# A change to a kernel

A Trainium2 kernel in raw Bass. Each change is traced through the code before it is run; then its result is given, and at the end why.

## The inputs

The reference program's inputs, by name, type and shape:

~~~text
L0_attn_x: float32 [4, 1024, 256]
L0_attn_in_proj_w: float32 [2176, 256]
L0_attn_conv_w: float32 [1024, 1, 4]
L0_attn_conv_b: float32 [1024]
L0_attn_A_param: float32 [16, 64, 64]
L0_attn_ln_w: float32 [1024]
L0_attn_ln_b: float32 [1024]
L0_attn_out_proj_w: float32 [256, 1024]
L0_ffn_router_weight: float32 [16, 256]
L0_ffn_e_bias: float32 [16]
L0_ffn_gate_w: float32 [16, 128, 256]
L0_ffn_up_w: float32 [16, 128, 256]
L0_ffn_down_w: float32 [16, 256, 128]
L0_ffn_sh_gate_w: float32 [256, 256]
L0_ffn_sh_up_w: float32 [256, 256]
L0_ffn_sh_down_w: float32 [256, 256]
~~~

## The kernel

This version passes the check below. Parts that the changes do not touch are left out, as marked.

~~~python
from contextlib import ExitStack
import concourse.bass as bass
from concourse import mybir
P = 128
D = 256
KT = D // P
TOK = 4096
TILE = 512
SUB = TILE // P
NT = TOK // TILE
E = 16
SH = 2
NU = SH + E
GROUPS = 4
EPG = E // GROUPS
NB = TOK // P
GT = (2, 4, 2)
NG = len(GT)
TILE0 = [sum(GT[0:g]) for g in range(NG)]
GB = [SUB * n for n in GT]
GMAX = max(GB)
NP = NB // 2
PAIR0 = [2 * t for t in TILE0]
RP = [(4 * n + E) // 4 * 2 for n in GB]
XG_OF = (0, 1, 0)
XQ = 4
YO = 4
GBUF = 4
PIECES_W = [(0, SH), (SH, SH + 6), (SH + 6, SH + 11), (SH + 11, NU)]
NORMALIZE_AT = {("route", 2): 2, ("both", 4): 3, ("both", 6): 4, ("both", 7): 5, ("shared", 8): 6, ("shared", 9): 7}
LATE = (10, 11)
PER = 6
WORDS = [(2 * n + PER - 1) // PER for n in RP]
ROUND = 8388608.0
SENTINEL = -3.0e38
TAKEN = -2.0e38
LN_EPS = 1e-5
DI = 1024
CT = DI // P
NST = 64
HALF = P // 2
TAPS = 4
BATCH = 4
PAIRS = DI // 2
COL_Z, COL_BC, COL_CB = DI, 2 * DI, 2 * DI + P
NCOL = 2 * DI + 2 * P
MAX_RATE = 1.25
# ... lines 48 to 51 left out
ALU = mybir.AluOpType
ACT = mybir.ActivationFunctionType
AX = mybir.AxisListType
def pairs_of_tiles(eng, body):
    for par in range(2):
        body(par, par)
    with eng.Fori(1, NT // 2) as i:
        for par in range(2):
            body(i * 2 + par, par)
def combine_at(g, b):
    return (16 + 2 * b) if g == 0 else (3 + 7 * b // 4)
# ... lines 63 to 82 left out
UNITS_OF = {"route": 0, "both": SH, "shared": SH, "routed": 1}
EVENTS = list(ffn_events())
OUTPUTS = [(kind, n) for kind, n in EVENTS if kind != "route"]
def ffn_block(nc, ctx, whole, consts, label, src, dst, scratch, w, shared_sems, nth):
    ident, upper, ones_m = consts["ident"], consts["upper"], consts["ones"]
    def sb(name, shape, dt=F32):
        return ctx.enter_context(nc.sbuf_tensor(f"{label}_{name}", shape, dt))
    def psum(name, shape):
        return ctx.enter_context(nc.psum_tensor(f"{label}_{name}", shape, F32))
    def sem(name):
        if name not in shared_sems:
            shared_sems[name] = whole.enter_context(nc.semaphore(f"ffn_{name}"))
        return shared_sems[name]
    def sems(name, n):
        return [sem(f"{name}{i}") for i in range(n)]
    xT_ps = psum("xT_ps", [P, 2, TILE])
    gu_ps = psum("gu_ps", [P, 2, TILE])
    hT_ps = psum("hT_ps", [P, 2, TILE])
    y_ps = psum("y_ps", [P, 2, TILE])
    wgu = sb("wgu", [P, NU, KT, 2 * P])
    wd = sb("wd", [P, NU, D])
    wr = sb("wr", [P, KT, E])
    xn = sb("xn", [P, NB, D])
    xin = sb("xin", [P, NT, SUB, D])
    xq = sb("xq", [P, XQ, SUB, D])
    gbuf = sb("gbuf", [P, GBUF, 4, D])
    yo = sb("yo", [P, YO, TILE])
    xT = sb("xT", [P, 2, TILE])
    sg = sb("sg", [P, 2, 2 * P])
    h = sb("h", [P, 2, 2 * P])
    hT = sb("hT", [P, 2, 2 * P])
    blank = gbuf[:, 0]
    bias = sb("bias", [P, E])
    later = sb("later", [P, GROUPS])
    half_neg = sb("half_neg", [P, SUB])
    bn = sb("bn", [P, SUB, 6])
    mv = sb("mv", [P, NT, SUB, 2])
    var = sb("var", [P, NT, SUB])
    rstd = sb("rstd", [P, NT, SUB])
    nbias = sb("nbias", [P, NT, SUB])
# ... lines 123 to 162 left out
    logits_in_psum = sem("logits_in_psum")
    logits_copied = sem("logits_copied")
    score_ready = sem("score_ready")
    mask_ready = sem("mask_ready")
# ... lines 167 to 169 left out
    weights_ready = sem("weights_ready")
    e_ready = sem("e_ready")
    words_in_psum = sem("words_in_psum")
    words_ready = sem("words_ready")
    scattered = sems("scattered", NG)
    gu_ready = sem("gu_ready")
    silu_done = sem("silu_done")
    h_ready = sem("h_ready")
    hT_in_psum = sem("hT_in_psum")
    hT_ready = sem("hT_ready")
    y_in_psum = sem("y_in_psum")
    part_out = sem("part_out")
    y_out = sem("y_out")
    yo_stored = sems("yo_stored", YO)
    gathered = sems("gathered", GBUF)
    combined = sem("combined")
    stored = sem("stored")
    chain = sem("chain")
    xg = [scratch["xg"][XG_OF[g]] for g in range(NG)]
# ... lines 189 to 192 left out
    yg_v = [a.rearrange("(q p s) d -> q p s d", p=P, s=SUB) for a in yg]
    at_event = {e: k for k, e in enumerate(EVENTS)}
    ROUTES = [(k, n) for k, (kind, n) in enumerate(EVENTS) if kind in ("route", "both")]
    COUNT_AT = [("both", 4), ("shared", 0), ("routed", (0, 5))]
    PACK_AT = [("both", 6), ("routed", (0, 1)), ("routed", (0, 9))]
    fresh = nth == 0
    def group_of_pair(r):
        return max(g for g in range(NG) if PAIR0[g] <= r)
    def routed_before(g):
        return sum(RP[0:g])
    def quad_no(g, q):
        return routed_before(g) // 2 + q
    def outputs_before(kinds, yy):
        return sum(kind in kinds for kind, _ in OUTPUTS[0:yy])
    def unit_table():
        j = yy = 0
        table = []
        for k, (kind, n) in enumerate(EVENTS):
            for u in range(UNITS_OF[kind]):
                table.append((kind, n, u, yy))
                j += 1
            yy += kind != "route"
        return table
    UNITS = unit_table()
    def done_at(j):
        if j < 2:
            return None
        kind, n, u, yy = UNITS[j - 2]
        return (kind, n, yy) if u == UNITS_OF[kind] - 1 else None
    block = ctx.enter_context(nc.Block())
    @block.sync
    def _(sp):
        def load_weights(piece):
            a, b = PIECES_W[piece]
            sp.dma_start(wgu[:, a:b].rearrange("p n k c -> p n (k c)"), w["gate_up"][:, a:b, :]).then_inc(w_in[piece], 16)
            sp.dma_start(wd[:, a:b, :], w["down"][:, a:b, :]).then_inc(w_in[piece], 16)
        def fill(g):
            for q in range(RP[g] // 2):
                sp.dma_start(xg_v[g][q], blank).then_inc(filled[g], 16)
        def load_quad(g, q):
            load = quad_no(g, q)
            if q == 0:
                sp.wait_ge(scattered[g], 16 * 4 * GB[g] * (nth + 1))
            if load >= XQ:
                old = load - XQ
                og = max(i for i in range(NG) if quad_no(i, 0) <= old)
                sp.wait_ge(xT_in_psum, at_event["routed", (og, 2 * (old - quad_no(og, 0)) + 1)] + 1)
            sp.dma_start(xq[:, load % XQ], xg_v[g][q]).then_inc(q_in[load % XQ], 16)
        def store_y(g, i):
            n = routed_before(g) + i
            sp.wait_ge(y_out, n + 1)
            sp.dma_start(yg_v[g][i // 2][:, 2 * (i % 2):2 * (i % 2) + 2, :],
                         yo[:, n % YO, :].rearrange("p (s d) -> p s d", s=2)).then_inc(yo_stored[n % YO], 16)
        def store_tile(t):
            sp.wait_ge(combined, SUB * (t + 1))
            if 2 * t + 1 in LATE:
                sp.wait_ge(part_out, outputs_before(("both", "shared"), [m for _, m in OUTPUTS].index(2 * t + 1)) + 1)
            sp.dma_start(dst_v[t], xin[:, t]).then_inc(stored, 16)
        sp.dma_start(wr[:], w["router"]).then_inc(small_in, 16)
# ... lines 252 to 288 left out
    def _(pool):
        G = nc.gpsimd
# ... lines 291 to 300 left out
        def rstd_of(t):
            pool.wait_ge(var_ready, t + 1)
            G.tensor_tensor(rstd[:, t], var[:, t], half_neg[:], ALU.pow).then_inc(rstd_ready, 1)
        def scatter(g, b):
            for k in range(4):
                G.indirect_dma_start(xg[g], bass.IndirectOffsetOnAxis(ap=rows[g][:, b, k:k + 1], axis=0),
                                     xn[:, SUB * TILE0[g] + b, :], None, bounds_check=2 * RP[g] * P - 1,
                                     oob_is_err=False).then_inc(scattered[g], 16)
        def scatter_group(g):
            pool.wait_ge(rows_ready, g + 1)
            if fresh and g < 2:
                pool.wait_ge(filled[g], 16 * (RP[g] // 2))
            if XG_OF[g] != g:
                pool.wait_ge(xT_in_psum, at_event["routed", (XG_OF[g], RP[XG_OF[g]] - 1)] + 1)
            for b in range(GB[g]):
                scatter(g, b)
                if g == 0 and b in (1, 2, 4, 6):
                    rstd_of(4 if b == 1 else 4 + b // 2)
# ... lines 319 to 340 left out
    def _(act):
        A = nc.scalar
        def normalize(t):
            act.wait_ge(x_in[t], 16)
            act.wait_ge(nbias_ready, t + 1)
            for s in range(SUB):
                A.activation(xn[:, t * SUB + s, :], xin[:, t, s, :], ACT.Identity, bias=nbias[:, t, s:s + 1],
                             scale=rstd[:, t, s:s + 1]).then_inc(xn_ready, 1)
        def take_xT(k):
            act.wait_ge(xT_in_psum, k + 1)
            A.copy(xT[:, k % 2], xT_ps[:, k % 2]).then_inc(xT_ready, 1)
        def copy_logits(r, k):
            g = group_of_pair(r)
            act.wait_ge(logits_in_psum, r + 1)
            if g == 2 and r == PAIR0[2]:
                act.wait_ge(weights_ready, 1)
            a = 2 * (r - PAIR0[g]) * E
            A.copy(score_of[g % 2][:, a:a + 2 * E], xT_ps[:, k % 2, 0:2 * E]).then_inc(logits_copied, 1)
        def squash(g):
            act.wait_ge(logits_copied, PAIR0[g] + 2 * GT[g])
            part = score_of[g % 2][:, 0:GB[g] * E]
            A.activation(part, part, ACT.Sigmoid).then_inc(score_ready, 1)
        def silu(j):
            act.wait_ge(gu_ready, j + 1)
            A.activation(sg[:, j % 2, :].rearrange("p (s i) -> p s i", s=2),
                         gu_ps[:, j % 2].rearrange("p (s c) -> p s c", s=2)[:, :, 0:P], ACT.Silu).then_inc(silu_done, 1)
        def take_y(g, i, yy):
            n = routed_before(g) + i
            act.wait_ge(y_in_psum, yy + 1)
            if n >= YO:
                act.wait_ge(yo_stored[n % YO], 16 * (n // YO))
            A.copy(yo[:, n % YO, :], y_ps[:, yy % 2]).then_inc(y_out, 1)
        normalize(0)
        take_xT(0)
        normalize(1)
        j = 0
        for k, (kind, n) in enumerate(EVENTS):
            if k + 1 < len(EVENTS):
                take_xT(k + 1)
            if kind in ("route", "both"):
                copy_logits(n, k)
                for g in range(NG):
# ... lines 383 to 392 left out
    def _(dve):
        V = nc.vector
        links = [0]
        def link(ins):
            links[0] += 1
            ins.then_inc(chain, 1)
            dve.wait_ge(chain, links[0])
        def new_chain():
            dve.sem_clear(chain)
            links[0] = 0
        def statistics(t):
            new_chain()
            dve.wait_ge(x_in[t], 16)
            for s in range(SUB):
                link(V.bn_stats(bn[:, s, :], xin[:, t, s, :]))
            for s in range(SUB):
                link(V.bn_aggr(mv[:, t, s, :], bn[:, s, :]))
            V.tensor_scalar(var[:, t], mv[:, t, :, 1], LN_EPS, None, ALU.add).then_inc(var_ready, 1)
        def shift_of(t):
            dve.wait_ge(rstd_ready, t + 1)
            V.scalar_tensor_tensor(out=nbias[:, t], in0=mv[:, t, :, 0], scalar=-1.0, in1=rstd[:, t],
                                   op0=ALU.mult, op1=ALU.mult).then_inc(nbias_ready, 1)
        def by_block(tile, g, c):
            return tile[:, 0:GB[g] * c].rearrange("p (s c) -> p s c", c=c)
        def by_group(tile, g):
            return tile[:, 0:GB[g] * E].rearrange("p (s g c) -> p s g c", g=GROUPS, c=EPG)
        def pair_of(tile, g):
            return tile[:, 0:GB[g] * GROUPS * 2].rearrange("p (s g c) -> p s g c", g=GROUPS, c=2)
# ... lines 421 to 448 left out
        def route_top_experts(g):
            new_chain()
            seek, found, top8 = by_block(seek_of, g, E + 4), by_block(found_of, g, E + 4), by_block(top8_of, g, 8)
            for s in range(GB[g]):
                ins = V.max(top8[:, s, :], seek[:, s, :])
            link(ins)
            link(V.memset(top8[:, :, 4:8], SENTINEL))
            for s in range(GB[g]):
                ins = V.match_replace(found[:, s, :], top8[:, s, :], seek[:, s, :], TAKEN)
            link(ins)
            V.tensor_tensor(by_block(mask_of, g, E), found[:, :, 0:E], seek[:, :, 0:E],
                            ALU.not_equal).then_inc(mask_ready, 1)
        def copy_counts(g, k):
            dve.wait_ge(counts_in_psum, g + 1)
            V.tensor_copy(counts_of[:, 0:2 * GB[g] * E], xT_ps[:, k % 2, 0:2 * GB[g] * E]).then_inc(counts_copied, 1)
            dve.wait_ge(counts_copied, g + 1)
# ... lines 465 to 497 left out
        def name_tiles(g):
            new_chain()
            if g:
                dve.wait_ge(words_ready, g)
            link(V.tensor_tensor(tiles[:, 3], tiles[:, 1], consts["row_no"][:, 0:1].broadcast_to([P, E]), ALU.is_le))
            link(V.tensor_reduce(e_of[:], tiles[:, 3], AX.X, ALU.add))
            V.tensor_scalar(e_of[:], e_of[:], float(E - 1), None, ALU.min).then_inc(e_ready, 1)
        def copy_words(g, k):
            dve.wait_ge(words_in_psum, g + 1)
            V.tensor_copy(words[g][:], xT_ps[0:1, k % 2, 0:WORDS[g]]).then_inc(words_ready, 1)
        def route_weights(g):
            new_chain()
            wt, tsum = by_block(wt_of, g, E), tsum_of[:, 0:GB[g]]
            link(V.tensor_tensor(wt, by_block(mask_of, g, E), by_block(score_of[g % 2], g, E), ALU.mult))
            link(V.tensor_reduce(tsum, wt, AX.X, ALU.add))
            link(V.tensor_scalar(tsum, tsum, 1e-20, None, ALU.add))
            link(V.reciprocal(tsum, tsum))
            link(V.tensor_scalar(tsum, tsum, 1.25, None, ALU.mult))
            V.tensor_tensor(wt, wt, tsum.unsqueeze(2).broadcast_to([P, GB[g], E]), ALU.mult).then_inc(weights_ready, 1)
            dve.wait_ge(weights_ready, g + 1)
        def order_weights(g, ks):
            new_chain()
            same, slot, s8 = by_block(tot_of, g, E), by_block(sc_of, g, E), by_block(s8_of, g, 8)
            for k in ks:
                link(V.tensor_tensor(same, slot, s8[:, :, k:k + 1].broadcast_to([P, GB[g], E]), ALU.is_equal))
                link(V.tensor_tensor(same, same, by_block(wt_of, g, E), ALU.mult))
                link(V.tensor_reduce(w4[g][:, :, k], same, AX.X, ALU.add))
        def gate(j):
            dve.wait_ge(silu_done, j + 1)
            V.tensor_tensor(h[:, j % 2, :].rearrange("p (s i) -> p s i", s=2),
                            gu_ps[:, j % 2].rearrange("p (s c) -> p s c", s=2)[:, :, P:2 * P],
                            sg[:, j % 2, :].rearrange("p (s i) -> p s i", s=2), ALU.mult).then_inc(h_ready, 1)
        def take_hT(j):
            dve.wait_ge(hT_in_psum, j + 1)
            V.tensor_copy(hT[:, j % 2], hT_ps[:, j % 2, 0:2 * P]).then_inc(hT_ready, 1)
        def take_part(r, yy):
            dve.wait_ge(y_in_psum, yy + 1)
            if r in LATE:
                dve.wait_ge(combined, 2 * r + 2)
            part = xin[:, r // 2, 2 * (r % 2):2 * (r % 2) + 2, :].rearrange("p s d -> p (s d)")
            V.scalar_tensor_tensor(out=part, in0=y_ps[:, yy % 2], scalar=0.5, in1=part,
                                   op0=ALU.mult, op1=ALU.add).then_inc(part_out, 1)
        def combine(g, b):
            n = SUB * TILE0[g] + b
            r = n // 2
            new_chain()
            if r not in LATE:
                dve.wait_ge(part_out, outputs_before(("both", "shared"), [m for _, m in OUTPUTS].index(r)) + 1)
            dve.wait_ge(gathered[n % GBUF], 64 * (nth * NB // GBUF + n // GBUF + 1))
            for k in range(4):
                ins = V.scalar_tensor_tensor(out=xin[:, n // SUB, n % SUB, :], in0=gbuf[:, n % GBUF, k, :],
                                             scalar=w4[g][:, b, k:k + 1], in1=xin[:, n // SUB, n % SUB, :],
                                             op0=ALU.mult, op1=ALU.add)
                if k < 3:
                    link(ins)
            ins.then_inc(combined, 1)
        def route_piece(g, i):
            if i == 0:
                route_group_sums(g)
            if i == 1:
                route_group_ranks(g)
            if i == 2:
                route_top_experts(g)
            if i == 5:
                place_bases(g)
            if i == 6:
                place_rows(g)
            if i == 7:
                name_tiles(g)
                route_weights(g)
            if i == 8:
                order_weights(g, (0, 1))
            if i == 9:
                order_weights(g, (2, 3))
# ... lines 572 to 582 left out
        shift_of(2)
        j = 0
        for k, (kind, n) in enumerate(EVENTS):
            if (kind, n) == ("route", 3):
                shift_of(3)
                for i in range(3):
                    route_piece(0, i)
            for u in range(UNITS_OF[kind]):
                gate(j)
                if j >= 1:
                    take_hT(j - 1)
                if done_at(j) and done_at(j)[0] != "routed":
                    take_part(*done_at(j)[1:])
                j += 1
            for g in range(NG):
                if (kind, n) == COUNT_AT[g]:
                    copy_counts(g, k)
                if (kind, n) == PACK_AT[g]:
                    copy_words(g, k)
            if (kind, n) == ("both", 4):
                route_piece(0, 5)
                route_piece(0, 6)
                statistics(4)
            if (kind, n) == ("both", 5):
                statistics(5)
                route_piece(0, 7)
                shift_of(4)
            if (kind, n) == ("both", 6):
                route_piece(0, 8)
                statistics(6)
# ... lines 613 to 632 left out
            if (kind, n) == ("routed", (0, 0)):
                route_piece(1, 9)
            if kind == "routed" and n[0] == 0 and n[1] > 0:
                route_piece(2, n[1] - 1)
            if kind == "routed" and n[0] > 0:
                for b in range(GB[n[0] - 1]):
                    if combine_at(n[0] - 1, b) == n[1]:
# ... lines 640 to 643 left out
            if (kind, n) == ("shared", 13):
                combine(1, 14)
                combine(1, 15)
            if (kind, n) == ("shared", 10):
                combine(2, 0)
                combine(2, 1)
            if (kind, n) == ("shared", 11):
                combine(2, 2)
                combine(2, 3)
        take_hT(j - 1)
        take_part(LATE[-1], len(OUTPUTS) - 1)
        for b in range(4, GB[2]):
            combine(2, b)
    @block.tensor
    def _(pe):
        T = nc.tensor
        def turn_x(k):
            kind, n = EVENTS[k]
            if kind == "routed":
                load = quad_no(n[0], n[1] // 2)
                pe.wait_ge(q_in[load % XQ], 16 * (load // XQ + 1))
                of = [xq[:, load % XQ, 2 * (n[1] % 2) + s, :] for s in range(2)]
            else:
                pe.wait_ge(xn_ready, SUB * (n // 2 + 1))
                of = [xn[:, 2 * n + s, :] for s in range(2)]
            if k >= 2 and EVENTS[k - 2][0] in ("route", "both"):
                pe.wait_ge(logits_copied, EVENTS[k - 2][1] + 1)
            for g in range(NG):
                if k >= 2 and EVENTS[k - 2] == COUNT_AT[g]:
                    pe.wait_ge(counts_copied, g + 1)
                if k >= 2 and EVENTS[k - 2] == PACK_AT[g]:
                    pe.wait_ge(words_ready, g + 1)
            for s in range(2):
                for d in range(KT):
                    c = (s * KT + d) * P
                    last = T.transpose(xT_ps[:, k % 2, c:c + P], of[s][:, d * P:(d + 1) * P], ident[:])
            last.then_inc(xT_in_psum, 1)
        def x_of(k, s, d):
            c = (s * KT + d) * P
            return xT[:, k % 2, c:c + P]
        def router(k, r):
            pe.wait_ge(xT_ready, k + 1)
            for s in range(2):
                for d in range(KT):
                    last = T.matmul(xT_ps[:, k % 2, s * E:(s + 1) * E], x_of(k, s, d), wr[:, d, :],
                                    start=(d == 0), stop=(d == KT - 1))
            last.then_inc(logits_in_psum, 1)
        def weight(of, e):
            if isinstance(e, int):
                return of[:, e, :]
            return of[:, bass.ds(e + SH, 1), :].rearrange("p o c -> p (o c)")
        def gate_up(j, k, experts):
            pe.wait_ge(xT_ready, k + 1)
            for s in range(2):
                for d in range(KT):
                    last = T.matmul(gu_ps[:, j % 2, s * 2 * P:(s + 1) * 2 * P], x_of(k, s, d),
                                    weight(wgu[:, :, d, :], experts[s]), start=(d == 0), stop=(d == KT - 1))
            last.then_inc(gu_ready, 1)
        def turn_h(j):
            pe.wait_ge(h_ready, j + 1)
            for s in range(2):
                last = T.transpose(hT_ps[:, j % 2, s * P:(s + 1) * P], h[:, j % 2, s * P:(s + 1) * P], ident[:])
            last.then_inc(hT_in_psum, 1)
        def down(j, yy, experts):
            pe.wait_ge(hT_ready, j + 1)
            if yy >= 2:
                if OUTPUTS[yy - 2][0] == "routed":
                    pe.wait_ge(y_out, outputs_before(("routed",), yy - 1))
                else:
                    pe.wait_ge(part_out, outputs_before(("both", "shared"), yy - 1))
            kind = UNITS[j][0]
            units = [j] if kind == "routed" else [j - 1, j]
            for s in range(2):
                for i in units:
                    last = T.matmul(y_ps[:, yy % 2, s * D:(s + 1) * D], hT[:, i % 2, s * P:(s + 1) * P],
                                    weight(wd, experts[i][s]), start=(i == units[0]), stop=(i == units[-1]))
            last.then_inc(y_in_psum, 1)
        def count(g, k):
            pe.wait_ge(mask_ready, g + 1)
            pe.wait_ge(logits_copied, PAIR0[g] + 2 * GT[g])
            m, n = mask_of[:, 0:GB[g] * E], GB[g] * E
            T.matmul(xT_ps[:, k % 2, 0:n], upper[:], m, start=True, stop=True)
            T.matmul(xT_ps[:, k % 2, n:2 * n], ones_m[:], m, start=True, stop=True).then_inc(counts_in_psum, 1)
        def pack(g, k):
            pe.wait_ge(e_ready, g + 1)
            T.matmul(xT_ps[0:1, k % 2, 0:WORDS[g]], e_of[:], consts["nibble"][:, 0:WORDS[g]],
                     start=True, stop=True).then_inc(words_in_psum, 1)
        def load_word(g, q):
            return pe.value_load(words[g][0:1, q:q + 1], min_val=0, max_val=(1 << 4 * PER) - 1)
        pe.wait_ge(consts["ready"], consts["count"])
        pe.wait_ge(small_in, 32)
        turn_x(0)
        j = 0
        experts, word = {}, {}
        for k, (kind, n) in enumerate(EVENTS):
            if k + 1 < len(EVENTS):
                turn_x(k + 1)
            if kind in ("route", "both"):
                router(k, n)
            if kind == "routed" and n == (0, 0):
                for piece in range(1, len(PIECES_W)):
                    pe.wait_ge(w_in[piece], 32)
            for u in range(UNITS_OF[kind]):
                if j == 0:
                    pe.wait_ge(w_in[0], 32)
                if kind == "routed":
                    g, i = n
                    if i == 0:
                        pe.wait_ge(words_ready, g + 1)
                        word[g, 0] = load_word(g, 0)
                    ex = [(word[g, (2 * i + s) // PER] >> (4 * ((2 * i + s) % PER))) & 15 for s in range(2)]
                else:
                    ex = [u, u]
                gate_up(j, k, ex)
                experts[j] = ex
                if kind == "routed" and (2 * n[1] + 2) % PER == 0 and n[1] + 1 < RP[n[0]]:
                    word[n[0], (2 * n[1] + 2) // PER] = load_word(n[0], (2 * n[1] + 2) // PER)
                if done_at(j):
                    down(j - 2, done_at(j)[2], experts)
                if j >= 1:
                    turn_h(j - 1)
                j += 1
            for g in range(NG):
                if (kind, n) == COUNT_AT[g]:
                    count(g, k)
                if (kind, n) == PACK_AT[g]:
                    pack(g, k)
        turn_h(j - 1)
        down(j - 1, len(OUTPUTS) - 1, experts)
def attn_block(nc, ctx, whole, consts, label, src, dst, scratch, w, used):
    ident = consts["ident"]
    def sb(name, shape, dt=F32):
        return ctx.enter_context(nc.sbuf_tensor(f"{label}_{name}", shape, dt))
    def psum(name, shape):
        return ctx.enter_context(nc.psum_tensor(f"{label}_{name}", shape, F32))
    def sem(name):
        return whole.enter_context(nc.semaphore(f"{label}_{name}"))
    mm_ps = psum("mm_ps", [P, 2, TILE])
    xu_ps = psum("xu_ps", [P, 2, TILE])
    zy_ps = psum("zy_ps", [P, 2, TILE])
    y_ps = psum("y_ps", [P, 2, TILE])
    xs = sb("xs", [P, 2, CT, TILE])
    win_hi = sb("win_hi", [P, KT, NCOL], F32R)
    win_lo = sb("win_lo", [P, KT, NCOL], F32R)
    wout = sb("wout", [P, CT, 2, D], F32R)
    taps = sb("taps", [P, CT, TAPS])
# ... lines 790 to 825 left out
    S = sb("S", [P, DI])
# ... lines 827 to 850 left out
    def after(eng, name, count):
        if not isinstance(count, int) or count > 0:
            eng.wait_ge(s[name], count)
    def settle(eng):
        eng.wait_ge(s["init_p"], INIT_P)
    src_v = src.rearrange("(s p) d -> p s d", p=P)
    dst_v = dst.rearrange("(s p) d -> p s d", p=P)
    HALF_COL = NCOL // 2
    PIECES = [(HALF_COL, NCOL), (0, HALF_COL)]
# ... lines 860 to 864 left out
    INIT_P = 15
# ... lines 866 to 868 left out
        def load_x(t):
            if isinstance(t, int):
                if t:
                    sp.wait_ge(s["ln_read"], t)
                sp.dma_start(x_ln[:], src_v[:, t * SUB:(t + 1) * SUB, :]).then_inc(s["x_in"], 16)
            else:
                at = sp.snap((t % NT) * SUB)
                sp.wait_ge(s["ln_read"], t)
                sp.dma_start(x_ln[:], src_v[:, bass.ds(at, SUB), :]).then_inc(s["x_in"], 16)
# ... lines 878 to 895 left out
        def tile_of(v, t):
            if isinstance(t, int):
                return v[:, t * SUB:(t + 1) * SUB, :]
            return v[:, bass.ds(sp.snap(t * SUB), SUB), :]
        def keep_bc(t, par):
            settle(sp)
            with sp.If(general == 1):
                sp.wait_ge(s["bc_copied"], 2 * (t + 1))
                sp.dma_start(bcg[par], bc[:]).then_inc(s["gbc_out"], 16)
        keep_bc(0, 0)
        def store(t):
            settle(sp)
            to = tile_of(dst_v, t)
            sp.wait_ge(s["out_added"], SUB * (t + 1))
            sp.dma_start(to, x_res[:]).then_inc(s["stored"], 16)
        def load_res(t):
            settle(sp)
            of = tile_of(src_v, t)
            after(sp, "stored", 16 * t)
            sp.dma_start(x_res[:], of).then_inc(s["res_in"], 16)
# ... lines 916 to 950 left out
    def _(pool):
        links = [0]
        def link(ins):
            links[0] += 1
            ins.then_inc(s["pchain"], 1)
            pool.wait_ge(s["pchain"], links[0])
        def new_chain():
            pool.sem_clear(s["pchain"])
            links[0] = 0
        G = nc.gpsimd
        made = [0]
        def make(ins):
            made[0] += 1
            ins.then_inc(s["init_p"], 1)
            pool.wait_ge(s["init_p"], made[0])
# ... lines 966 to 986 left out
        def rstd_of(t):
            pool.wait_ge(s["var_ready"], t + 1)
            G.tensor_tensor(rstd[:], var[:], half_neg[:], ALU.pow).then_inc(s["rstd_ready"], 1)
        def scale_bc(t, par, parts=range(3)):
            pool.wait_ge(s["bc_copied"], 2 * (t + 1))
            for i in parts:
                k, n = ((0, P), (1, P), (0, HALF))[i]
                G.tensor_tensor(g[0:n, i, :].rearrange("p (q t) -> p q t", q=SUB),
                                bc[0:n, k, :].rearrange("p (q t) -> p q t", q=SUB),
                                tab[0:n, i, :].unsqueeze(1).broadcast_to([n, SUB, P]), ALU.mult).then_inc(s["g_ready"], 1)
        def rest_of_m(t, par):
            pool.wait_ge(s["m_hi_ready"], t + 1)
            G.tensor_tensor(m_lo[:, par], m_full[:], m_hi[:, par].bitcast(F32), ALU.subtract).then_inc(s["m_lo_ready"], 1)
# ... lines 1000 to 1014 left out
        pool.wait_ge(s["init_a"], 1)
        G.tensor_scalar(rate[:], rate[:], -1.0, -MAX_RATE, ALU.mult, ALU.max).then_inc(s["rate_ready"], 1)
        rstd_of(0)
        a, b = PIECES[1]
# ... lines 1019 to 1060 left out
    def _(act):
        A = nc.scalar
# ... lines 1063 to 1079 left out
        def round_xT(t, par):
            act.wait_ge(s["xT_in_psum"], t + 1)
            A.copy(xT_hi[:, par], mm_ps[:]).then_inc(s["xT_hi_ready"], 1)
        def copy_bc(t, par, i):
            act.wait_ge(s["bc_in_psum"], 2 * t + i + 1)
            after(act, "g_ready", 3 * t)
            A.copy(bc[:, i, :], mm_ps[:, i, :]).then_inc(s["bc_copied"], 1)
        def round_g(t, par):
            act.wait_ge(s["g_ready"], 3 * (t + 1))
            A.copy(g1_hi[:, par, :], g[:, 0, :]).then_inc(s["g_hi_ready"], 1)
            A.copy(g23_hi[:, 0, :], g[:, 1, :]).then_inc(s["g_hi_ready"], 1)
            A.copy(g23_hi[0:HALF, 1, :], g[0:HALF, 2, :]).then_inc(s["g_hi_ready"], 1)
        def round_bo(t, par):
            act.wait_ge(s["bo_in_psum"], t + 1)
            A.copy(bo_hi[:, par].rearrange("p q t -> p (q t)"), mm_ps[:, 0, :]).then_inc(s["bo_hi_ready"], 1)
        def round_m(t, par):
            act.wait_ge(s["m_masked"], t + 1)
            A.copy(m_hi[:, par], m_full[:]).then_inc(s["m_hi_ready"], 1)
        def copy_xp(t, par, j):
            act.wait_ge(s["xp_in_psum"], CT * t + j + 1)
            after(act, "conv_done", CT * t + j - 1)
            A.copy(raw[:, j % 2, TAPS - 1:], mm_ps[:, j % 2, :])
            A.activation(xs[:, par, j, :], mm_ps[:, j % 2, :], ACT.Identity, bias=vecs[:, 0, j:j + 1],
                         scale=taps[:, j, TAPS - 1:TAPS]).then_inc(s["raw_ready"], 1)
        def silu_x(t, par, j):
            act.wait_ge(s["conv_done"], CT * t + j + 1)
            A.activation(xs[:, par, j, :], xs[:, par, j, :], ACT.Silu).then_inc(s["xs_ready"], 1)
        def round_ynT(c):
            act.wait_ge(s["yn_in_psum"], c + 1)
            after(act, "out_in_psum", c)
            A.copy(ynT_hi[:].rearrange("p c t -> p (c t)"), zy_ps[:].rearrange("p b t -> p (b t)")).then_inc(s["ynT_hi_ready"], 1)
        def round_X(c):
            act.wait_ge(s["X_in_psum"], c + 1)
            after(act, "y_in_psum", c)
            A.copy(X_hi[:], xu_ps[:].rearrange("p b t -> p (b t)")).then_inc(s["X_hi_ready"], 1)
        def silu_z(c):
            act.wait_ge(s["z_in_psum"], c + 1)
            after(act, "y_gated", c)
            A.activation(sz[:], zy_ps[:].rearrange("p b t -> p (b t)"), ACT.Silu).then_inc(s["z_ready"], 1)
        round_xT(0, 0)
        for i in range(2):
# ... lines 1121 to 1126 left out
        for j in range(2, CT):
            if j == 2:
                act.wait_ge(s["bias_in_psum"], 1)
                A.copy(bias_out[:], y_ps[:, 0, 0:D]).then_inc(s["init_a"], 1)
            silu_x(0, 0, j - 2)
            copy_xp(0, 0, j)
# ... lines 1133 to 1191 left out
    def _(dve):
        V = nc.vector
        links = [0]
        def link(ins):
            links[0] += 1
            ins.then_inc(s["chain"], 1)
            dve.wait_ge(s["chain"], links[0])
        def new_chain():
            dve.sem_clear(s["chain"])
            links[0] = 0
        def statistics(t):
            new_chain()
            dve.wait_ge(s["x_in"], 16 * (t + 1))
            for i in range(SUB):
                link(V.bn_stats(bn[:, i, :], x_ln[:, i, :]))
            for i in range(SUB):
                link(V.bn_aggr(mv[:, i, :], bn[:, i, :]))
            V.tensor_scalar(var[:], mv[:, :, 1], LN_EPS, None, ALU.add).then_inc(s["var_ready"], 1)
        def normalize(t):
            dve.wait_ge(s["rstd_ready"], t + 1)
            after(dve, "xT_in_psum", t)
            for i in range(SUB):
                V.tensor_scalar(xn[:, i, :], x_ln[:, i, :], mv[:, i, 0:1], rstd[:, i:i + 1],
                                ALU.subtract, ALU.mult).then_inc(s["xn_ready"], 1)
            dve.wait_ge(s["xn_ready"], SUB * (t + 1))
            V.memset(bn[:, 0, 0:1], 0.0).then_inc(s["ln_read"], 1)
        def rest_of_xT(t, par):
            dve.wait_ge(s["xT_hi_ready"], t + 1)
            V.tensor_tensor(xT_lo[:, par], mm_ps[:], xT_hi[:, par].bitcast(F32), ALU.subtract).then_inc(s["xT_lo_ready"], 1)
        def rest_of_g(t, par):
            dve.wait_ge(s["g_hi_ready"], 3 * (t + 1))
            for i in range(3):
                gh_, gl_, n = ((g1_hi[:, par, :], g1_lo[:, par, :], P), (g23_hi[:, 0, :], g23_lo[:, 0, :], P),
                               (g23_hi[:, 1, :], g23_lo[:, 1, :], HALF))[i]
                V.tensor_tensor(gl_[0:n], g[0:n, i, :], gh_[0:n].bitcast(F32), ALU.subtract).then_inc(s["g_lo_ready"], 1)
        def rest_of_bo(t, par):
            dve.wait_ge(s["bo_hi_ready"], t + 1)
            V.tensor_tensor(bo_lo[:, par].rearrange("p q t -> p (q t)"), mm_ps[:, 0, :],
                            bo_hi[:, par].rearrange("p q t -> p (q t)").bitcast(F32), ALU.subtract).then_inc(s["bo_lo_ready"], 1)
        def mask_m(t, par):
            settle(dve)
            dve.wait_ge(s["m_in_psum"], t + 1)
            after(dve, "m_lo_ready", t)
            V.copy_predicated(m_full[:], causal[:].unsqueeze(1).broadcast_to([P, SUB, P]),
                              mm_ps[:, 1, :].rearrange("p (q t) -> p q t", q=SUB)).then_inc(s["m_masked"], 1)
        def convolve(t, par, j):
            new_chain()
            dve.wait_ge(s["tap0_ready"], CT * t + j + 1)
            acc = xs[:, par, j, :]
            for k in range(1, TAPS - 1):
                ins = V.scalar_tensor_tensor(out=acc, in0=raw[:, j % 2, k:k + TILE], scalar=taps[:, j, k:k + 1], in1=acc,
                                             op0=ALU.mult, op1=ALU.add)
                if k < TAPS - 2:
                    link(ins)
            ins.then_inc(s["conv_done"], 1)
        def rest_of_ynT(c):
            dve.wait_ge(s["ynT_hi_ready"], c + 1)
            V.tensor_tensor(ynT_lo[:].rearrange("p c t -> p (c t)"), zy_ps[:].rearrange("p b t -> p (b t)"),
                            ynT_hi[:].rearrange("p c t -> p (c t)").bitcast(F32), ALU.subtract).then_inc(s["ynT_lo_ready"], 1)
        def add_out(t, c, q):
            dve.wait_ge(s["out_in_psum"], c + 1)
            dve.wait_ge(s["res_biased"], t + 1)
            V.tensor_tensor(x_res[:, q, :], xu_ps[:, 0, D:2 * D], x_res[:, q, :], ALU.add).then_inc(s["half_added"], 1)
            dve.wait_ge(s["half_added"], c + 1)
            V.tensor_tensor(x_res[:, q, :], xu_ps[:, 0, 0:D], x_res[:, q, :], ALU.add).then_inc(s["out_added"], 1)
# ... lines 1257 to 1275 left out
        for j in range(CT):
            if j == 2:
                dve.wait_ge(s["bias_in_psum"], 1)
                V.tensor_tensor(wout_raw, wout_raw, vecs[:, 1, :].unsqueeze(2).broadcast_to([P, CT, D]),
                                ALU.mult).then_inc(s["init_v"], 1)
            if j == 5:
                dve.wait_ge(s["w_hi"], 3)
# ... lines 1283 to 1291 left out
        def rest_of_X(c):
            dve.wait_ge(s["X_hi_ready"], c + 1)
            V.tensor_tensor(X_lo[:], xu_ps[:].rearrange("p b t -> p (b t)"), X_hi[:].bitcast(F32),
                            ALU.subtract).then_inc(s["X_lo_ready"], 1)
        rest_of_X(0)
        def tile(t, par):
            nx = 1 - par
            for q in range(SUB):
# ... lines 1300 to 1304 left out
                with dve.If(general == 1):
# ... lines 1306 to 1313 left out
                    with dve.Fori(0, PAIRS) as pair:
                        dve.sem_clear(s["gchain"])
                        dve.wait_ge(s["gx_in"], 32)
                        dve.sem_clear(s["gx_in"])
                        V.tensor_tensor(gx, gx, gb, ALU.mult).then_inc(s["gchain"], 1)
                        dve.wait_ge(s["gchain"], 1)
                        V.tensor_tensor_scan(gh, ga[:, bass.ds(pair, 1)].broadcast_to([P, P]), gx,
                                             gs[:, bass.ds(pair, 1)], ALU.mult, ALU.add).then_inc(s["gchain"], 1)
                        dve.wait_ge(s["gchain"], 2)
                        V.tensor_copy(gs[:, bass.ds(pair, 1)], gh[:, P - 1:P]).then_inc(s["gchain"], 1)
                        dve.wait_ge(s["gchain"], 3)
                        V.tensor_tensor(gh, gh, gc, ALU.mult).then_inc(s["gh_ready"], 1)
                    V.memset(flag_f[:, 1:2], 0.0).then_inc(s["S_ready"], 1)
                    settle(dve)
                    dve.wait_ge(s["S_ready"], c + 1)
                with dve.Else():
# ... lines 1330 to 1334 left out
                    else:
                        V.scalar_tensor_tensor(out=S[:], in0=S[:], scalar=chunk_decay[:, 0:1], in1=u,
                                               op0=ALU.mult, op1=ALU.add).then_inc(s["S_ready"], 1)
                convolve(t + 1, nx, 2 * q)
                if q == 3:
# ... lines 1340 to 1343 left out
                after(dve, "yn_in_psum", c)
                V.tensor_tensor(yn[:], y_ps[:].rearrange("p b t -> p (b t)"), sz[:], ALU.mult).then_inc(s["y_gated"], 1)
                if q == 2:
                    rest_of_bo(t + 1, nx)
# ... lines 1348 to 1360 left out
                dve.wait_ge(s["yrstd_ready"], c + 1)
                V.tensor_scalar(yn[:], yn[:], ymv[:, 0:1], yrstd[:, 0:1], ALU.subtract, ALU.mult).then_inc(s["yn_ready"], 1)
                rest_of_X(c + 1)
                if q == 1:
# ... lines 1365 to 1372 left out
    def _(pe):
        def product(out, w_hi, w_lo, x_hi, x_lo, start, stop):
            nc.tensor.matmul(out, w_hi, x_hi, start=start, stop=False)
            nc.tensor.matmul(out, w_hi, x_lo, start=False, stop=False)
            return nc.tensor.matmul(out, w_lo, x_hi, start=False, stop=stop)
        def transpose_xn(t):
            pe.wait_ge(s["xn_ready"], SUB * (t + 1))
            after(pe, "raw_ready", CT * t)
            for k in range(KT):
                for i in range(SUB):
                    last = nc.tensor.transpose(mm_ps[:, k, i * P:(i + 1) * P], xn[:, i, k * P:(k + 1) * P], ident[:])
            last.then_inc(s["xT_in_psum"], 1)
        def project(out, col, par):
            for k in range(KT):
                last = product(out, win_hi[:, k, col:col + P], win_lo[:, k, col:col + P], xT_hi[:, par, k, :],
                               xT_lo[:, par, k, :], k == 0, k == KT - 1)
            return last
        def project_bc(t, par):
            for i, col in enumerate((COL_BC, COL_CB)):
                if isinstance(t, int) and t == 0:
                    pe.wait_ge(s["xT_lo_ready"], 1)
                else:
                    pe.wait_ge(s["raw_ready"], CT * t + i + 1)
                project(mm_ps[:, i, :], col, par).then_inc(s["bc_in_psum"], 1)
        def project_x(t, par, j, before, count):
            pe.wait_ge(s[before], count)
            project(mm_ps[:, j % 2, :], j * P, par).then_inc(s["xp_in_psum"], 1)
        def decays(t, par):
            pe.wait_ge(s["raw_ready"], CT * t + (CT if isinstance(t, int) and t == 0 else 6))
            pe.wait_ge(s["g_lo_ready"], 3 * (t + 1))
            for q in range(SUB):
# ... lines 1404 to 1414 left out
        def transpose_yn(c):
            pe.wait_ge(s["z_ready"], c + 2)
            pe.wait_ge(s["yn_ready"], c + 1)
            for j in range(CT):
                last = nc.tensor.transpose(zy_ps[:, j // SUB, (j % SUB) * P:(j % SUB + 1) * P], yn[:, j * P:(j + 1) * P], ident[:])
            last.then_inc(s["yn_in_psum"], 1)
        def project_out(c, left):
            pe.wait_ge(s["ynT_lo_ready"], c + 1)
            pe.wait_ge(s[left], c + 2)
            for j in range(CT):
                nc.tensor.matmul(xu_ps[:, 0, :], ynT_hi[:, j, :], wout[:, j].rearrange("p h d -> p (h d)"),
                                 start=(j == 0), stop=False)
                last = nc.tensor.matmul(xu_ps[:, 0, 0:D], ynT_lo[:, j, :], wout[:, j, 0, :], start=False,
                                        stop=(j == CT - 1))
            last.then_inc(s["out_in_psum"], 1)
        def project_z(c, par, q, n):
            if n == 0:
                after(pe, "ynT_lo_ready", c - 1)
            col = COL_Z + n * TILE
            for k in range(KT):
                xh, xl = xT_hi[:, par, k, q * P:(q + 1) * P], xT_lo[:, par, k, q * P:(q + 1) * P]
                last = product(zy_ps[:, n, :], xh, xl, win_hi[:, k, col:col + TILE], win_lo[:, k, col:col + TILE],
                               k == 0, k == KT - 1)
            if n == 1:
                last.then_inc(s["z_in_psum"], 1)
        def transpose_x(t, c, par, q):
            if q == 0:
                pe.wait_ge(s["xs_ready"], CT * (t + 1))
            if isinstance(c, int) and c < 2:
                after(pe, "S_ready", c)
            else:
                pe.wait_ge(s["out_added"], c - 1)
            for j in range(CT):
                last = nc.tensor.transpose(xu_ps[:, j // SUB, (j % SUB) * P:(j % SUB + 1) * P],
                                           xs[:, par, j, q * P:(q + 1) * P], ident[:])
            last.then_inc(s["X_in_psum"], 1)
# ... lines 1451 to 1481 left out
        def tile(t, par):
            nx = 1 - par
            for q in range(SUB):
# ... lines 1485 to 1503 left out
                with pe.If(general == 1):
                    with pe.Fori(0, PAIRS) as pair:
                        pe.wait_ge(s["gh_ready"], 1)
                        pe.sem_clear(s["gh_ready"])
                        nc.tensor.matmul(y_ps[:].rearrange("p b t -> p (b t)")[:, bass.ds(pair * 2, 2)], gh, pick[:],
                                         start=True, stop=True).then_inc(s["pair_done"], 1)
                    nc.tensor.matmul(y_ps[:, 1, TILE - 2:TILE], gh, pick[:], start=True, stop=True).then_inc(s["y_in_psum"], 1)
                with pe.Else():
                    if q == 0:
# ... lines 1513 to 1551 left out
def program(nc, x, in_proj, out_proj, conv_w, conv_b, ln_w, ln_b, A, A_pairs, gate_up, down, router, e_bias, out):
    def scratch(name, shape):
        return nc.dram_tensor(name, shape, F32, kind="Internal").ap()
# ... lines 1555 to 1558 left out
    with ExitStack() as whole:
        def const(name, shape):
            return whole.enter_context(nc.sbuf_tensor(name, shape, F32))
        ident, upper, ones = const("ident", [P, P]), const("upper", [P, P]), const("ones", [P, P])
        row_no, nibble = const("row_no", [P, 1]), const("nibble", [P, max(WORDS)])
        ready = whole.enter_context(nc.semaphore("ident_ready"))
        pool, steps = nc.gpsimd, [0]
        def step(ins):
            steps[0] += 1
            ins.then_inc(ready, 1)
            pool.wait_ge(ready, steps[0])
# ... lines 1570 to 1593 left out
def kernel(**inputs):
# ... lines 1595 to 1598 left out
    def channels(name):
        a = i[name].reshape(CT, P, -1).transpose(1, 0, 2)
        return a if a.shape[2] > 1 else a[:, :, 0]
# ... lines 1602 to 1608 left out
    arrays = dict(
# ... lines 1610 to 1616 left out
        A=i[attn + "A_param"].reshape(DI, NST),
# ... lines 1618 to 1625 left out
    for name, a in arrays.items():
        data[f"in_{name}"] = np.ascontiguousarray(a)
        args.append(nc.dram_tensor(f"in_{name}", a.shape, mybir.dt.from_np(a.dtype), kind="ExternalInput").ap())
    args.append(nc.dram_tensor("out", (TOK, D), F32, kind="ExternalOutput").ap())
# ... lines 1630 to 1633 left out
~~~

## The check

Each version is built for the chip and then run in the instruction-level simulator with its race detector on. The run must end, and the outputs must be finite and agree with the reference within bounds. A version can fail by a data race, a semaphore race, a deadlock, NaN or inf, wrong values, a read of memory that it has not written, or a refusal by the build. The simulator fills memory that was never written with NaN and refuses most reads of bytes that still belong to an earlier tile.

## Change 1, to the kernel above

~~~diff
--- before.py
+++ after.py
@@ -110,7 +110,7 @@
     xT = sb("xT", [P, 2, TILE])
     sg = sb("sg", [P, 2, 2 * P])
     h = sb("h", [P, 2, 2 * P])
-    hT = sb("hT", [P, 2, 2 * P])
+    hT = sb("hT", [P, 4, 2 * P])
     blank = gbuf[:, 0]
     bias = sb("bias", [P, E])
     later = sb("later", [P, GROUPS])
@@ -176,7 +176,7 @@
     silu_done = sem("silu_done")
     h_ready = sem("h_ready")
     hT_in_psum = sem("hT_in_psum")
-    hT_ready = sem("hT_ready")
+    hT_done = sems("hT_done", 2)
     y_in_psum = sem("y_in_psum")
     part_out = sem("part_out")
     y_out = sem("y_out")
@@ -214,6 +214,8 @@
             yy += kind != "route"
         return table
     UNITS = unit_table()
+    def routed_units(j):
+        return sum(kind == "routed" for kind, _, _, _ in UNITS[0:j])
     def done_at(j):
         if j < 2:
             return None
@@ -362,8 +364,11 @@
             A.activation(part, part, ACT.Sigmoid).then_inc(score_ready, 1)
         def silu(j):
             act.wait_ge(gu_ready, j + 1)
-            A.activation(sg[:, j % 2, :].rearrange("p (s i) -> p s i", s=2),
-                         gu_ps[:, j % 2].rearrange("p (s c) -> p s c", s=2)[:, :, 0:P], ACT.Silu).then_inc(silu_done, 1)
+            if UNITS[j][0] == "routed":
+                A.activation(sg[:, j % 2, :].rearrange("p (s i) -> p s i", s=2),
+                             gu_ps[:, j % 2].rearrange("p (s c) -> p s c", s=2)[:, :, 0:P], ACT.Silu).then_inc(silu_done, 1)
+            else:
+                A.activation(sg[:, j % 2, :], gu_ps[:, j % 2, 0:2 * P], ACT.Silu).then_inc(silu_done, 1)
         def take_y(g, i, yy):
             n = routed_before(g) + i
             act.wait_ge(y_in_psum, yy + 1)
@@ -524,12 +529,15 @@
                 link(V.tensor_reduce(w4[g][:, :, k], same, AX.X, ALU.add))
         def gate(j):
             dve.wait_ge(silu_done, j + 1)
-            V.tensor_tensor(h[:, j % 2, :].rearrange("p (s i) -> p s i", s=2),
-                            gu_ps[:, j % 2].rearrange("p (s c) -> p s c", s=2)[:, :, P:2 * P],
-                            sg[:, j % 2, :].rearrange("p (s i) -> p s i", s=2), ALU.mult).then_inc(h_ready, 1)
+            if UNITS[j][0] == "routed":
+                V.tensor_tensor(h[:, j % 2, :].rearrange("p (s i) -> p s i", s=2),
+                                gu_ps[:, j % 2].rearrange("p (s c) -> p s c", s=2)[:, :, P:2 * P],
+                                sg[:, j % 2, :].rearrange("p (s i) -> p s i", s=2), ALU.mult).then_inc(h_ready, 1)
+            else:
+                V.tensor_tensor(hT[:, j % 4], gu_ps[:, j % 2, 2 * P:4 * P], sg[:, j % 2, :], ALU.mult).then_inc(hT_done[j % 2], 1)
         def take_hT(j):
-            dve.wait_ge(hT_in_psum, j + 1)
-            V.tensor_copy(hT[:, j % 2], hT_ps[:, j % 2, 0:2 * P]).then_inc(hT_ready, 1)
+            dve.wait_ge(hT_in_psum, routed_units(j) + 1)
+            V.tensor_copy(hT[:, j % 4], hT_ps[:, j % 2, 0:2 * P]).then_inc(hT_done[j % 2], 1)
         def take_part(r, yy):
             dve.wait_ge(y_in_psum, yy + 1)
             if r in LATE:
@@ -589,7 +597,7 @@
                     route_piece(0, i)
             for u in range(UNITS_OF[kind]):
                 gate(j)
-                if j >= 1:
+                if j >= 1 and UNITS[j - 1][0] == "routed":
                     take_hT(j - 1)
                 if done_at(j) and done_at(j)[0] != "routed":
                     take_part(*done_at(j)[1:])
@@ -650,7 +658,6 @@
             if (kind, n) == ("shared", 11):
                 combine(2, 2)
                 combine(2, 3)
-        take_hT(j - 1)
         take_part(LATE[-1], len(OUTPUTS) - 1)
         for b in range(4, GB[2]):
             combine(2, b)
@@ -675,11 +682,11 @@
                     pe.wait_ge(words_ready, g + 1)
             for s in range(2):
                 for d in range(KT):
-                    c = (s * KT + d) * P
+                    c = (2 * d + s) * P
                     last = T.transpose(xT_ps[:, k % 2, c:c + P], of[s][:, d * P:(d + 1) * P], ident[:])
             last.then_inc(xT_in_psum, 1)
         def x_of(k, s, d):
-            c = (s * KT + d) * P
+            c = (2 * d + s) * P
             return xT[:, k % 2, c:c + P]
         def router(k, r):
             pe.wait_ge(xT_ready, k + 1)
@@ -694,18 +701,29 @@
             return of[:, bass.ds(e + SH, 1), :].rearrange("p o c -> p (o c)")
         def gate_up(j, k, experts):
             pe.wait_ge(xT_ready, k + 1)
-            for s in range(2):
-                for d in range(KT):
-                    last = T.matmul(gu_ps[:, j % 2, s * 2 * P:(s + 1) * 2 * P], x_of(k, s, d),
-                                    weight(wgu[:, :, d, :], experts[s]), start=(d == 0), stop=(d == KT - 1))
+            if j >= 2 and UNITS[j - 2][0] != "routed":
+                pe.wait_ge(hT_done[j % 2], j // 2)
+            if UNITS[j][0] == "routed":
+                for s in range(2):
+                    for d in range(KT):
+                        last = T.matmul(gu_ps[:, j % 2, s * 2 * P:(s + 1) * 2 * P], x_of(k, s, d),
+                                        weight(wgu[:, :, d, :], experts[s]), start=(d == 0), stop=(d == KT - 1))
+            else:
+                for half in range(2):
+                    for d in range(KT):
+                        last = T.matmul(gu_ps[:, j % 2, half * 2 * P:(half + 1) * 2 * P],
+                                        wgu[:, experts[0], d, half * P:(half + 1) * P],
+                                        xT[:, k % 2, 2 * d * P:2 * (d + 1) * P], start=(d == 0), stop=(d == KT - 1))
             last.then_inc(gu_ready, 1)
         def turn_h(j):
-            pe.wait_ge(h_ready, j + 1)
+            pe.wait_ge(h_ready, routed_units(j) + 1)
             for s in range(2):
                 last = T.transpose(hT_ps[:, j % 2, s * P:(s + 1) * P], h[:, j % 2, s * P:(s + 1) * P], ident[:])
             last.then_inc(hT_in_psum, 1)
         def down(j, yy, experts):
-            pe.wait_ge(hT_ready, j + 1)
+            pe.wait_ge(hT_done[j % 2], j // 2 + 1)
+            if UNITS[j][0] != "routed":
+                pe.wait_ge(hT_done[(j - 1) % 2], (j - 1) // 2 + 1)
             if yy >= 2:
                 if OUTPUTS[yy - 2][0] == "routed":
                     pe.wait_ge(y_out, outputs_before(("routed",), yy - 1))
@@ -715,7 +733,7 @@
             units = [j] if kind == "routed" else [j - 1, j]
             for s in range(2):
                 for i in units:
-                    last = T.matmul(y_ps[:, yy % 2, s * D:(s + 1) * D], hT[:, i % 2, s * P:(s + 1) * P],
+                    last = T.matmul(y_ps[:, yy % 2, s * D:(s + 1) * D], hT[:, i % 4, s * P:(s + 1) * P],
                                     weight(wd, experts[i][s]), start=(i == units[0]), stop=(i == units[-1]))
             last.then_inc(y_in_psum, 1)
         def count(g, k):
@@ -760,7 +778,7 @@
                     word[n[0], (2 * n[1] + 2) // PER] = load_word(n[0], (2 * n[1] + 2) // PER)
                 if done_at(j):
                     down(j - 2, done_at(j)[2], experts)
-                if j >= 1:
+                if j >= 1 and UNITS[j - 1][0] == "routed":
                     turn_h(j - 1)
                 j += 1
             for g in range(NG):
@@ -768,7 +786,6 @@
                     count(g, k)
                 if (kind, n) == PACK_AT[g]:
                     pack(g, k)
-        turn_h(j - 1)
         down(j - 1, len(OUTPUTS) - 1, experts)
 def attn_block(nc, ctx, whole, consts, label, src, dst, scratch, w, used):
     ident = consts["ident"]
~~~

### Trace

Step 1. The diff in order.
- `hT` goes from 2 to 4 slots of [P, 256] fp32, which adds 2048 bytes per partition.
- `hT_ready` is replaced by `hT_done0` and `hT_done1`.
- `routed_units(j)` counts routed units before j.
- `silu`: a non-routed unit reads `gu_ps[:, j % 2, 0:256]` as one run.
- `gate`: a non-routed unit writes `hT[:, j % 4]` and increments `hT_done[j % 2]`, not `h_ready`.
- `take_hT` has a new wait count, slot and semaphore, and runs only for routed units. The final call is gone.
- `turn_x` and `x_of` use column (2d+s)*P.
- `gate_up`: a new wait on `hT_done`, and a transposed product for non-routed units.
- `turn_h` runs only for routed units. The final call is gone.
- `down` waits on `hT_done` and reads `hT[:, i % 4]`.

Step 2. Is the transposed product right? With d=0 the moving operand is `xT[:, k % 2, 0:256]`, with d=1 it is 256:512. `turn_x` puts (s=0,d=0) at 0, (1,0) at 128, (0,1) at 256 and (1,1) at 384, so each run holds both token blocks of one d. The stationary operand `wgu[:, e, d, half*P:(half+1)*P]` is [128,128]. Half 0 fills bank columns 0:256 with the gate transposed, half 1 fills 256:512 with the up part. Each group ends before the next `start` in that bank, so cleared written-bits harm nothing. `hT` becomes hidden by token, as `down` needs for its `lhsT`. The values hold. The new `tensor_tensor` has one PSUM and one SBUF input, which is legal.

Step 3. Do the counts agree? Every unit i increments `hT_done[i % 2]` once. For i=0,1,2,3 the targets i//2+1 are 1,1,2,2. `take_hT(j-2)` is queued before `gate(j)`, so each parity rises in unit order. `gate_up(j)` waits for j//2, which is unit j-2's value. `h_ready` and `hT_in_psum` count routed units only, and their waits use `routed_units(j)+1`. These match.

Step 4. Is `hT` overwritten early? For shared units a and a+1, `down(a+1)` is issued in trip a+3. `gate(a+4)` needs `silu(a+4)`, hence `gate_up(a+4)`, which is queued after that `down`. The Trainium skill's TensorEngine page states that matmuls complete in program order. Slots a+2 and a+3 are distinct modulo 4. This closes, and the same chain covers a routed unit's slot.

Step 5. `gu_ps`, `sg`, `h`, `hT_ps`. For shared j-2 the new wait protects `gu_ps[j % 2]`. For routed j-2, `turn_h(j-2)` in trip j-1 does. `silu(j)` follows `gate_up(j)`, so `sg` is free. `turn_h(j)` in trip j+1 follows `down(j-2)` of trip j, which waited for `take_hT(j-2)` if that unit is routed. These close.

Step 6. The tail. The last output is shared pair 11, so its units need no transpose. `down(j-1, ...)` waits on both parities. `take_part` then waits on `y_in_psum`. No missing increment appears.

Step 7. Which waits left with the removed `turn_h` calls for shared units? Formerly, inside a two-unit event with units j and j+1, `turn_h(j)` ran in the second trip and waited for `gate(j)`. That gate waits for `silu(j)`, which ACT queues after that event's `copy_logits`. So anything PE issued after the units was ordered after the logits copy. Does something rely on this?

Step 8. Take event ("both", 4), a `COUNT_AT[0]` event. `router(k, 4)` writes `xT_ps[:, k % 2, 0:32]`, and ACT's `copy_logits(4, k)` reads those columns and brings `logits_copied` to 5. At the end of the event PE issues `count(0, k)`, whose first matmul writes `xT_ps[:, k % 2, 0:n]` with n = 8*16 = 128. Its second writes 128:256. Columns 0:32 are the logits of pair 4, in the same bank.

Step 9. Which waits stand before that write? `count` waits `logits_copied` for `PAIR0[0] + 2 * GT[0]` = 0+4 = 4, reached by pairs 0 to 3. It needed 5. `mask_ready` for 1 comes from `route_top_experts(0)`, called on DVE at ("route", 3), before the gates of ("both", 4). The exact ACT place of `squash(0)` is in left-out lines; its printed wait is also for 4 and does not require pair 4.

Step 10. Could the new PE waits restore the order? `gate_up(j)` waits `xT_ready` k+1, from `take_xT(k)`, which precedes the logits copy. `gate_up(j+1)` may wait for unit j-1, and a `down` in this event for units before j. If these are the first units, j=0 and 1, neither exists. The y-bank waits concern older outputs. None needs `silu(j)` or `gate(j)` of this event. `turn_x(k+1)` was issued before `router`, and its successor that waits `logits_copied` 5 comes after `count`. No printed line orders `copy_logits(4, k)` before `count`. An intermediate delay from two units' matmuls is timing, not an order.

Step 11. Is a semaphore needed when the columns might be disjoint? They overlap, and the Trainium skill's PSUM page also says that engines touching one bank and quadrant must be kept apart by a semaphore. A late ACT read would receive counts instead of logits.

Step 12. Is `pack` similar? At ("both", 6), `pack(0, k)` writes partition 0, columns 0:8 of the bank that holds pair 6's logits. It waits only `e_ready` 1, produced by `name_tiles(0)` at ("both", 5). Again the removed `turn_h` ordered it after `copy_logits(6, k)`. The counts at ("shared", 0) and ("routed", (0, 5)) have no logits in their banks.

Step 13. Space: the large printed FFN tensors with `hT` come to 174208 bytes, plus 1536 for the three square constants. The routing tensors are partly left out, so the total cannot be formed, but the growth is only 2 KiB against usable space of about 208 KiB. How the shared semaphores are reset between layers is also left out.

Step 14. Weighing. Arithmetic, slots and counts hold, and no cycle of waits is seen. The missing order between ACT's logits read and PE's count write is met first, at ("both", 4), with a second one at ("both", 6). Since nothing printed orders the pair, the race detector is forecast to report a data race on `xT_ps`.

Verdict before the run: it fails with a data race (chance of passing: 8 in 100).

### Result

The version failed with a data race.

~~~text
PsumBankConflict: PSUM bank conflict (core 0): PE WRITE(f1_xT_ps) and the earlier Activation READ(f1_xT_ps) both use PSUM bank 0, partitions 0-31, and nothing orders them: the earlier instruction is Activation instruction #24 and engine PE is only synchronized with Activation instructions through #22.
Prior Instruction I-1306 : ACT TensorCopy wait:S[ffn_logits_in_psum]>=5 out=[dt.float32@f1_score1_set:[[256, 128], [1, 32]]] in=[dt.float32@f1_xT_ps_set:[[1024, 128], [1, 32]]]  update:S[ffn_logits_copied]++1
Current Instruction I-3619 :  PE Matmult wait:S[ffn_logits_copied]>=4 out=[dt.float32@f1_xT_ps_set:[[1024, 128], [1, 128]]] in=[dt.float32@f1_mask_set:[[256, 128], [1, 128]], dt.float32@upper_set:[[128, 128], [1, 128]]] start_tensor_calc=True stop_tensor_calc=True tile_size=(128, 128) tile_position=(0, 0) 
~~~

## Trying a fix

Steps 8 to 10 found it: Activation instruction #24 is `copy_logits` of pair 4, and PE, synchronized only through #22, issues `count(0, k)` after `logits_copied` 4. The repair must supply 5 there and, for step 12's `pack(0, k)`, 7, because the removed `turn_h` waits no longer do.

~~~diff
--- before.py
+++ after.py
@@ -784,6 +784,10 @@
             for g in range(NG):
                 if (kind, n) == COUNT_AT[g]:
+                    if kind == "both":
+                        pe.wait_ge(logits_copied, n + 1)
                     count(g, k)
                 if (kind, n) == PACK_AT[g]:
+                    if kind == "both":
+                        pe.wait_ge(logits_copied, n + 1)
                     pack(g, k)
         down(j - 1, len(OUTPUTS) - 1, experts)
~~~

`copy_logits(n, k)` increments `logits_copied` to n + 1, so PE writes counts after 5 and words after 7. The copy needs only `router` and `take_xT(k + 1)`, whose PE producers are already issued, so no cycle is added. The shared and routed count and pack events carry no logits. No storage or increment changes. The remaining risk is a hidden dependence in left-out lines, such as the reset of `hT_done`, but the printed slots and counts close. Chance of passing: 85 in 100.

The patched version passed the check.

The run confirms that the two waits satisfy the check; the patched version was not run on a chip. They cure the fault: PE waits for the copy whose bank it overwrites, and gives up only that overlap. "needs only `router` and `take_xT(k + 1)`" leaves out earlier work in ACT's queue. One wait before the `for g` loop would also do, at every "both" event. No run tested the `pack` wait alone.

## Why change 1 failed

The deciding rule is in the message and on the Trainium skill's PSUM page: two engines that use one bank and quadrant must be ordered. Before the change, `turn_h` in the second trip gave that order through `h_ready`, `gate` and `silu`; that `silu` is queued after the copy in lines left out. A chip could be harmed, by a collision or by counts read as logits; whether its timing ever overlaps them was not run.

The trace in hindsight. The forecast was right. Step 7 decided it by asking which waits left with `turn_h`, and steps 8 to 10 named the exact pair. Recounted, n = 8*16 = 128, and for `pack` RP[0] = 24 gives 8 words; step 13's 174208 also holds. Step 7 rests on left-out lines for the place of `silu`, and the message agrees with its conclusion. Step 12's second fault, `pack` at `("both", 6)`, was not reached by the failing run; the patched version closes it with the wait for 7. The clean run of the patched version supports the slot and count arguments of steps 2 to 6.

To carry over. When a change drops a transpose step and its semaphore wait for some units, list every later access on that engine that was ordered through it, here PE writes into a PSUM bank that ACT still reads, and compare each remaining wait's count with the other engine's last read or write there.
